# A change to a kernel

A Trainium2 kernel in raw Bass for eight cores. Each change is traced through the code before it is run; then its result is given, and at the end why.

## The inputs

The reference program's inputs, by name, type and shape, before any split over the cores:

~~~text
x: float32 [2, 1024, 256]
cond_1024: float32 [2, 256]
L0_cond_wi: float32 [256, 256]
L0_cond_ni: float32 [256]
L0_cond_wf: float32 [256, 256]
L0_cond_nf: float32 [256]
L0_cond_wg: float32 [256, 256]
L0_cond_ng: float32 [256]
L0_cond_wo: float32 [256, 256]
L0_cond_no_: float32 [256]
L0_cond_gn: float32 [256]
L0_cond_wm1: float32 [2048, 256]
L0_cond_nm1: float32 [256]
L0_cond_wm2: float32 [256, 1024]
L0_cond_nm2: float32 [1024]
L0_cond_wa0: float32 [256, 256]
L0_cond_na0: float32 [256]
L0_cond_wa1: float32 [1792, 256]
L0_cond_na1: float32 [256]
L0_cond_wa2: float32 [256, 896]
L0_cond_na2: float32 [896]
L0_cond_wa3: float32 [1536, 256]
L0_cond_ba3: float32 [1536]
L0_cond_na3: float32 [256]
L0_cond_wr: float32 [1536]
L0_cond_wa4: float32 [1536, 1536]
L0_cond_ba4: float32 [1536]
L0_cond_na4: float32 [1536]
L1_cond_Wqkv: float32 [256, 768]
L1_cond_bqkv: float32 [768]
L1_cond_Wproj: float32 [256, 256]
L1_cond_bproj: float32 [256]
L1_cond_W1: float32 [256, 1024]
L1_cond_b1: float32 [1024]
L1_cond_W2: float32 [1024, 256]
L1_cond_b2: float32 [256]
L1_cond_Wt: float32 [256, 1536]
L1_cond_bt: float32 [1536]
L1_cond_g1: float32 [256]
L1_cond_be1: float32 [256]
L1_cond_g2: float32 [256]
L1_cond_be2: float32 [256]
L2_cond_g1: float32 [256]
L2_cond_w_ada1: float32 [512, 256]
L2_cond_b_ada1: float32 [512]
L2_cond_w_qkv: float32 [768, 256]
L2_cond_b_qkv: float32 [768]
L2_cond_w_proj: float32 [256, 256]
L2_cond_b_proj: float32 [256]
L2_cond_g2: float32 [256]
L2_cond_w_ada2: float32 [512, 256]
L2_cond_b_ada2: float32 [512]
L2_cond_w_fc1: float32 [1024, 256]
L2_cond_b_fc1: float32 [1024]
L2_cond_w_fc2: float32 [256, 1024]
L2_cond_b_fc2: float32 [256]
L3_cond_norm1_w: float32 [256]
L3_cond_film1_w: float32 [256, 512]
L3_cond_film1_b: float32 [512]
L3_cond_q_w: float32 [256, 256]
L3_cond_q_b: float32 [256]
L3_cond_k_w: float32 [256, 256]
L3_cond_k_b: float32 [256]
L3_cond_v_w: float32 [256, 256]
L3_cond_v_b: float32 [256]
L3_cond_proj_w: float32 [256, 256]
L3_cond_proj_b: float32 [256]
L3_cond_norm2_w: float32 [256]
L3_cond_film2_w: float32 [256, 512]
L3_cond_film2_b: float32 [512]
L3_cond_mlp_w1: float32 [256, 1024]
L3_cond_mlp_b1: float32 [1024]
L3_cond_mlp_w2: float32 [1024, 256]
L3_cond_mlp_b2: float32 [256]
~~~

## The kernel

This version passes the check below. Parts that the changes do not touch are left out, as marked.

~~~python
from contextlib import ExitStack
import numpy as np
import concourse.bass as bass
from concourse import mybir
F32 = mybir.dt.float32
BF16 = mybir.dt.bfloat16
ACT = mybir.ActivationFunctionType
ALU = mybir.AluOpType
AX = mybir.AxisListType
NCORES, BATCHES = 8, 2
GROUP = NCORES // BATCHES
P = 128
B, L, D = 1, 1024, 256
# ... lines 14 to 23 left out
H, HD = 16, 16
# ... lines 25 to 28 left out
BANK = 512
MAGIC = 1.5 * 2.0 ** 23
def ranges(items):
    at, out = 0, {}
# ... lines 33 to 77 left out
    def upto(self, n):
        return self.sem, self.base + n
# ... lines 80 to 103 left out
def keep_warm(nc, m, bank, n):
    for _ in range(n):
        nc.tensor.transpose(m.ps[:, bank * BANK:bank * BANK + P], m.ident[:, :], m.ident[:, :])
def over_tiles(row, tiles=CT):
# ... lines 108 to 110 left out
        self.whole, self.at = whole, 0
# ... lines 112 to 129 left out
def condition(nc, m, S, io):
# ... lines 131 to 173 left out
        at, n = VECS[name]
        return io["vecs"][at:at + n].partition_broadcast(B)
    def part(name):
        at, n = ADA[name]
# ... lines 178 to 200 left out
    tail = slice(2 * piece // 3, piece)
    act_tail, dve_tail = slice(2 * piece // 3, 5 * piece // 6), slice(5 * piece // 6, piece)
# ... lines 203 to 206 left out
    with nc.Block() as block:
# ... lines 208 to 269 left out
        def _(act):
# ... lines 271 to 317 left out
            big_sum(0, wa4_in[0], 0, slice(0, piece))
            ints("wa2")
            big_sum(1, wa4_in[1], 1, slice(0, piece))
# ... lines 321 to 323 left out
            big_sum(2, wa4_in[2], 2, slice(0, piece))
# ... lines 325 to 327 left out
            big_sum(3, wa4_in[3], 3, slice(0, piece))
            big_sum(4, wa4_in[4], 4, slice(0, piece))
            big_sum(5, wa4_in[LAST], LAST, slice(0, tail.start))
# ... lines 331 to 603 left out
        at, n = W0_RAW[name], W0[name][1]
        return self.m.arena[:, at:at + n]
    def magnitudes(self, act):
        for n, (i, at) in enumerate(self.parts):
# ... lines 608 to 614 left out
        for n, (i, at) in enumerate(self.parts):
# ... lines 616 to 633 left out
        at, n = W0[name]
# ... lines 635 to 638 left out
class LaterParams:
# ... lines 640 to 645 left out
        two = lambda ap: ap.rearrange("b (i d) -> b i d", i=2)
        at = B * PMAX * D
# ... lines 648 to 655 left out
        at, n = COND[name]
# ... lines 657 to 670 left out
        at, n = COND[f"ada{i + 1}"]
# ... lines 672 to 698 left out
    def product(self, pe, j, bank):
        name, block = self.PARTS[j]
        if name == "Wt":
            x, cols = self.m.cond_cols[:, 1, :], slice(block * BANK, (block + 1) * BANK)
        else:
            x, cols = self.m.cond_cols[:, 0, :], slice(0, BANK)
# ... lines 705 to 735 left out
        at, size = VECS[name]
# ... lines 737 to 767 left out
    at, n = PARAMS[f"L{layer}"]
# ... lines 769 to 779 left out
    at = PARAMS[f"L{layer}"][0]
# ... lines 781 to 785 left out
        at, n = WL[name]
        sp.dma_start(raw[:, at:at + n], io[f"w{layer}"][:, at:at + n]).then_inc(done.sem, 16)
def hgrn_gates(nc, m, S, g, io):
# ... lines 789 to 816 left out
    with nc.Block() as block:
# ... lines 818 to 821 left out
        def _(dve):
# ... lines 823 to 875 left out
            for c in range(CH):
                if c == CH - 1:
                    later.to_ternary(dve)
                tiles = slice(c * CT, (c + 1) * CT)
# ... lines 880 to 900 left out
        def _(pe):
            def turn(c):
# ... lines 903 to 931 left out
            turn(0)
# ... lines 933 to 938 left out
            turn(1)
# ... lines 940 to 984 left out
    a.at = 3 * T * D
# ... lines 986 to 990 left out
    a.at = RAW_AT
# ... lines 992 to 1142 left out
def turn_chunk(nc, m, pe, src, c, rows_there, turned, read, tiles=CT):
# ... lines 1144 to 1148 left out
        bank = (6 + k) * BANK
# ... lines 1150 to 1164 left out
        at = 2 * BANK + t * D
# ... lines 1166 to 1174 left out
        at = 2 * BANK + t * D
# ... lines 1176 to 1180 left out
    at = VECS[{2: "L2_b_proj", 3: "L3_proj_b"}[layer]][0] - VECS[LAYER_ROWS[layer][0]][0]
# ... lines 1182 to 1204 left out
def ternary_mlp(nc, m, S, io, layer):
# ... lines 1206 to 1213 left out
        at, n = table[name]
# ... lines 1215 to 1221 left out
        at = VECS["L2_vb"][0]
# ... lines 1223 to 1259 left out
    with nc.Block() as block:
# ... lines 1261 to 1400 left out
        def _(pool):
# ... lines 1402 to 1428 left out
            def low_piece(i):
                cols = slice(i * qkv_n // QKV_PIECES, (i + 1) * qkv_n // QKV_PIECES)
# ... lines 1431 to 1465 left out
        def _(pe):
# ... lines 1467 to 1482 left out
            def up(i, part):
# ... lines 1484 to 1491 left out
                for j in range(HID // BANK):
                    cols = slice(part * HID + j * BANK, part * HID + (j + 1) * BANK)
# ... lines 1494 to 1660 left out
        a.at = AHEAD_AT
        self.rows, self.dq = a.f32(1, CT, D), a.f32(2, CT)
# ... lines 1663 to 1764 left out
        at, n = WL[name]
# ... lines 1766 to 1772 left out
def attention_rows(nc, m, S, io, layer):
# ... lines 1774 to 1782 left out
    a.at = T * D
    qf = a.f32(4, CW)
    a.at = 2 * T * D + STACK_WORDS
# ... lines 1786 to 1798 left out
    at, n = WL["qkv"]
# ... lines 1800 to 1803 left out
    with nc.Block() as block:
        @block.sync
        def _(sp):
# ... lines 1807 to 1809 left out
            def write_pair(c, pair):
                for half, (src, done) in enumerate(zip(halves, (qk_high, qk_low))):
                    sp.wait_ge(*done.upto(4 * c + 2 * (pair + 1)))
                    sp.dma_start(io["qk"][half, pair::2, :, c * CW:(c + 1) * CW].rearrange("b p n -> p b n"),
                                 src[:, c, pair::2, :]).then_inc(qk_out[pair].sem, 16)
# ... lines 1815 to 1929 left out
                    if dense:
                        act.wait_ge(*qk_mm.upto(4 * c + n + 1))
                        src = m.ps[:, i * BANK:(i + 1) * BANK]
                    else:
                        act.wait_ge(*scaled.upto(4 * c + n + 1))
                        src = qf[:, i, :]
                    nc.scalar.activation(q_high[c][i], src, ACT.Identity, bias=qk_bias[i]).then_inc(qk_high.sem, 1)
                    if n == 1 and c + 1 < CH:
                        turned_rows(c + 1)
                if not dense and c + 1 < CH:
                    scale_rows(c + 1)
        @block.tensor
        def _(pe):
            def turn(c):
                if dense:
                    turn_chunk(nc, m, pe, hf[:, c % 2] if c else first.rows[:, 0], c, first.of(c, film_ready), turned, low_ready)
                    return
                if c:
                    pe.wait_ge(*dq_ready.upto(c))
                    keep_warm(nc, m, 4, 20)
                turn_chunk(nc, m, pe, hf[:, c % 2] if c else first.rows[:, 0], c, first.of(c, film_ready), turned, high_ready)
                pe.wait_ge(*high_ready.upto(2 * (c + 1)))
                for t in range(CT):
                    mm = nc.tensor.matmul(m.ps[:, 6 * BANK + t * P:6 * BANK + (t + 1) * P], dq[:, c % 2, t:t + 1].to_broadcast([P, P]),
                                          m.ident[:, :], start=True, stop=True)
                mm.then_inc(dq_mm.sem, 1)
            def qk_products(c):
                p = c % 2
                pe.wait_ge(*(low_ready if dense else high_ready).upto(2 * (c + 1)))
                for n, i in enumerate(QK_ORDER):
                    if c:
                        pe.wait_ge(*(qk_low if dense else scaled).upto(4 * (c - 1) + n + 1))
                    cols = slice(i * P, (i + 1) * P)
                    if dense:
                        pairs = [(w[j][:, k, cols], (high, low)[l][:, p, k, :]) for k in range(KD) for j, l in ((0, 0), (0, 1), (1, 0))]
                    else:
                        pairs = [(w[0][:, k, cols], high[:, p, k, :]) for k in range(KD)]
                    split_products(nc, m.ps[:, i * BANK:(i + 1) * BANK], pairs).then_inc(qk_mm.sem, 1)
                    if n == (1 if dense else 3) and c + 1 < CH:
                        turn(c + 1)
            def v_products(c):
                p = c % 2
                if c:
                    pe.wait_ge(*v_ready.upto(CT * c))
                cols = slice(2 * D, 3 * D)
                for t in range(CT):
                    toks = slice(t * P, (t + 1) * P)
                    if dense:
                        pairs = [((high, low)[l][:, p, k, toks], w[j][:, k, cols]) for k in range(KD) for j, l in ((0, 0), (0, 1), (1, 0))]
                    else:
                        pairs = [(high[:, p, k, toks], w[0][:, k, cols]) for k in range(KD)]
                    mm = split_products(nc, m.ps[:, 4 * BANK + t * D:4 * BANK + (t + 1) * D], pairs)
                    if t % 2:
                        mm.then_inc(v_mm.sem, 1)
            turn(0)
            for c in range(CH):
                qk_products(c)
            if not dense:
                keep_warm(nc, m, 4, 40)
            for c in range(CH):
                v_products(c)
            keep_warm(nc, m, 6, WARM_ROWS)
    first.close(S)
    S.close(var_ready=CH - 1, rstd_ready=CH - 1, film_ready=CH - 1, turned=2 * CH, high_ready=2 * CH, low_ready=2 * CH if dense else 0, qk_mm=4 * CH,
            qk_high=4 * CH, qk_low=4 * CH, v_mm=2 * CH, v_ready=T, dq_mm=0 if dense else CH, dq_ready=0 if dense else CH,
            scaled=0 if dense else 4 * CH, qk_out0=32 * CH, qk_out1=32 * CH, cols_in=16 if layer == 1 else 0,
            rows_in=ROW_LOADS, film_in=16 * B)
SHIFT = 3 * HD
HALF_ROWS = P // 2
LOADS = 12
TWO_ONES = float(np.array([0x3F803F80], np.uint32).view(np.float32)[0])
AHEAD = TB // CT * (B - 1)
SLOTS = 3
HALF = L // 2
NH = 2 * NG
TQ = HALF // P
UNITS = HG * TQ * 2
STEP_UNITS = UNITS // TB
STEP_ORDER = (("keys", 0), "tile", ("keys", 1), ("values", 0), "tile", "tile", ("values", 1), "tile")
OUT_STEP = 2
# ... lines 2010 to 2017 stand in the diff
    i = h // 2
    return i // (H // HG), i % (H // HG), h % 2
class Stacks:
    def __init__(self, m, S, io):
        a = Arena(m.arena)
        a.at = 2 * T * D
        self.q, self.k = a.bf16(STACKS, HG // 2, L), a.bf16(STACKS, HG // 2, L)
        self.key_words = m.arena[:, 2 * T * D + STACK_WORDS // 2:2 * T * D + STACK_WORDS]
        self.arrived = S(*(f"stack_in{i}" for i in range(STACKS)))
        self.preset, self.first_in = S("preset", "first_in")
        self.io = io
    def load(self, sp, i):
        b, hg, _ = place(2 * i)
        cols = slice(b * L, (b + 1) * L)
        self._queries(sp, i % STACKS, hg, slice(0, L), cols, self.arrived[i % STACKS])
        self._keys(sp, i % STACKS, hg, slice(0, L), cols, self.arrived[i % STACKS])
    def load_first_keys(self, sp, c):
        cols = slice(c * HALF, (c + 1) * HALF)
        self._keys(sp, 0, place(0)[1], cols, cols, self.first_in)
    def load_first_queries(self, sp, c):
        cols = slice(c * HALF, (c + 1) * HALF)
        self._queries(sp, 0, place(0)[1], cols, cols, self.arrived[0] if c else self.first_in)
    def _rows(self, half, blk, hg, odd, cols):
        rows = self.io["qk"][half, blk + hg // 2, 64 * (hg % 2):64 * (hg % 2) + 64, cols]
        return rows.rearrange("(j two p) n -> two p j n", two=2, p=HD)[odd]
    def _queries(self, sp, s, hg, to, cols, arrived):
        for odd in range(2):
            for r, half in enumerate((0, 0, 1)):
                at = HALF_ROWS * odd + r * HD
                sp.dma_start(self.q[at:at + HD, s, :, to], self._rows(half, 0, hg, odd, cols)).then_inc(arrived.sem, 16)
    def _keys(self, sp, s, hg, to, cols, arrived):
        for odd in range(2):
            for r, half in enumerate((0, 1, 0)):
                at = HALF_ROWS * odd + r * HD
                sp.dma_start(self.k[at:at + HD, s, :, to], self._rows(half, 2, hg, odd, cols)).then_inc(arrived.sem, 16)
    def clear(self, pool):
        for odd in range(2):
            pool.memset(self.key_words[HALF_ROWS * odd + 32:HALF_ROWS * (odd + 1), :], TWO_ONES).then_inc(self.preset.sem, 1)
def attention(nc, m, S, io, layer):
    s_mm, maxed, neg_ready, max_turned, max_read = S("s_mm", "maxed", "neg_ready", "max_turned", "max_read")
    row_in = S(*(f"row_in{i}" for i in range(2)))
    st_mm, exped, pv_mm, ot_ready, o_turned, normed, v_copied, ones_set = S(
        "st_mm", "exped", "pv_mm", "ot_ready", "o_turned", "normed", "v_copied", "ones_set")
    w_high, = S("w_high")
    pair_mm, pair_read, qk_out1 = S("pair_mm", "pair_read", "qk_out1")
    negated, = S("negated")
    high_pieces = [(name, WL[name][0] + at, BANK) for name in LATER for at in range(0, WL[name][1], BANK)] if layer == 1 else []
    later_in = dict(zip(LATER, S(*(f"next_in_{n}" for n in LATER))))
    stacks = Stacks(m, S, io)
    stack_in, q_st, k_st = stacks.arrived, stacks.q, stacks.k
    a = Arena(m.arena)
    v = a.f32(T, D)
    o_rows = a.f32(T, D)
    a.at += STACK_WORDS
    v_st = a.f32(2, TB, HG, 32)
    prob = a.f32(SLOTS, HG, HALF)
    o_t = a.f32(2, HALF)
    maxes, neg = a.f32(2, UNITS // 2, 2), a.f32(2, UNITS // 2)
    max_t, first_max_t = a.bf16(2, P), a.bf16(HALF)
    rec = a.f32(2, TQ, HG)
    above = a.f32(FIRST_PAIRS, 2, HALF)
    minus_k = a.bf16(HG // 2, HALF)
    assert a.at <= RAW_AT + WL["proj"][0]
    m.o = o_rows
    scale = HD ** -0.5
    ch = m.dve_chain
    steps = NH * TB
    units = FIRST_UNITS + (NH - 1) * UNITS
    def first_col(pair, odd):
        return (2 * (pair // TQ) + odd) * TQ + pair % TQ
    def unit_at(u):
        if u < FIRST_UNITS:
            return 0, first_col(*divmod(u, 2)), 1
        h, n = divmod(u - FIRST_UNITS, UNITS)
        two, half, odd = n // 4, n // 2 % 2, n % 2
        return h + 1, (2 * (two // TQ) + odd) * TQ + two % TQ, half
    def last_of(h):
        return FIRST_UNITS + h * UNITS
    fills = {step: [] for step in range(-1, steps)}
    done, last_turn = 0, steps
    for step in fills:
        upto = min(FIRST_UNITS + STEP_UNITS * (step + 1) + AHEAD_UNITS, units)
        if step == last_turn:
            fills[step].append(("turn", NH - 1))
        for u in range(done, upto):
            fills[step].append(("unit", u))
            h, n = divmod(u - FIRST_UNITS, UNITS)
            if u >= FIRST_UNITS and n + 1 == (TURN_BEHIND if h else 2):
                fills[step].append(("turn", h))
# ... lines 2107 to 2121 left out
    def shift_row(j):
        return slice(HALF_ROWS * (j % 2) + SHIFT, HALF_ROWS * (j % 2) + SHIFT + 1)
    RING = (0, 1, 7)
    PV_BANK = 6 * BANK
    def ring_bank(x):
        return RING[slot_of[x] % len(RING)] * BANK
    def first_shifts(eng, odd):
        eng.dma_start(q_st[shift_row(odd), 0, :, 0:HALF], first_max_t[odd:HG:2, :]).then_inc(row_in[0].sem, 16)
    with nc.Block() as block:
        @block.sync
        def _(sp):
            def load_maxima(h):
# ... lines 2134 to 2137 left out
                for j in range(HG if h else 0):
                    sp.dma_start(q_st[shift_row(j), s, j // 2, q * HALF:(q + 1) * HALF],
# ... lines 2140 to 2170 left out
                                           v[:, b * TB + t, hg * HG * HD:(hg + 1) * HG * HD].rearrange("p (j d) -> p j d", j=HG))
                    if t < TB - 1:
                        m.pool_chain.mark(ins)
                ins.then_inc(v_copied.sem, 1)
        @block.tensor
        def _(pe):
            def fill(x):
                n, bank = slot_of[x], ring_bank(x)
                if n >= len(RING):
                    what, j = ring[n - len(RING)]
                    pe.wait_ge(*{"unit": maxed, "turn": max_read, "out": normed}[what].upto(j + 1))
                if x[0] == "out":
                    turn_outputs(x[1], bank)
                    return
                if x[0] == "turn":
                    pe.wait_ge(*neg_ready.upto(x[1] + 1))
                    if x[1] == 0:
                        for t in range(TQ):
                            mm = nc.tensor.transpose(m.ps[0:HG, bank + t * P:bank + (t + 1) * P], neg[:, 0, t::TQ], m.ident[:, :])
                        mm.then_inc(max_turned.sem, 1)
                        return
                    nc.tensor.transpose(m.ps[0:HG * TQ, bank:bank + P], neg[:, x[1] % 2, :], m.ident[:, :]).then_inc(max_turned.sem, 1)
                    return
                h, col, half = unit_at(x[1])
                i = h // 2
                if h == 1 and x[1] == last_of(0):
                    pe.wait_ge(*stack_in[0].upto(16 * LOADS // 2))
                if h and h % 2 == 0 and x[1] == last_of(h - 1):
                    pe.wait_ge(*stack_in[i % STACKS].upto(loaded(i % STACKS, i // STACKS + 1)))
                row_scores(h, col, half, bank).then_inc(s_mm.sem, 1)
            def row_scores(h, col, half, bank):
                s, j, q = h // 2 % STACKS, col // TQ, TQ * (h % 2) + col % TQ
                rows = slice(HALF_ROWS * (j % 2), HALF_ROWS * (j % 2) + SHIFT)
                return nc.tensor.matmul(m.ps[:, bank:bank + BANK], q_st[rows, s, j // 2, q * P:(q + 1) * P],
                                        k_st[rows, s, j // 2, half * BANK:(half + 1) * BANK], start=True, stop=True)
            def spread(pair):
                if pair >= 2:
                    pe.wait_ge(*pair_read.upto(pair - 1))
                for n in range(2):
                    if n and pair == 0:
                        pe.wait_ge(*negated.upto(1))
                    for odd in range(2):
                        bank, col = (2 + 2 * (pair % 2) + odd) * BANK, first_col(pair, odd)
                        j, t = divmod(col, TQ)
                        rows = slice(HALF_ROWS * odd, HALF_ROWS * odd + SHIFT)
                        keys = minus_k[rows, j // 2, :] if n else k_st[rows, 0, j // 2, 0:HALF]
                        mm = nc.tensor.matmul(m.ps[:, bank:bank + BANK], q_st[rows, 0, j // 2, t * P:(t + 1) * P], keys,
                                              start=(n == 0), stop=(n == 1))
                mm.then_inc(pair_mm.sem, 1)
            def key_scores(step, r):
                h, t = step // TB, step % TB
                s, q = h // 2 % STACKS, h % 2
                if t == 0 and r == 0:
                    pe.wait_ge(*row_in[q].upto(rows_of(h)))
                if step:
                    pe.wait_ge(*exped.upto(2 * (step - 1) + r + 1))
                for j in (2 * r, 2 * r + 1):
                    bank = (2 + j) * BANK
                    rows = slice(HALF_ROWS * (j % 2), HALF_ROWS * (j % 2) + SHIFT + 1)
                    mm = nc.tensor.matmul(m.ps[:, bank:bank + BANK], k_st[rows, s, r, t * P:(t + 1) * P],
                                          q_st[rows, s, r, q * HALF:(q + 1) * HALF], start=True, stop=True)
                mm.then_inc(st_mm.sem, 1)
            def values(step, r):
                h, t = step // TB, step % TB
                if r == 0:
                    if t == 0:
                        if h % 2 == 0:
                            pe.wait_ge(*v_copied.upto(h // 2 + 1))
                        if h:
                            pe.wait_ge(*ot_ready.upto(h))
                    pe.wait_ge(*exped.upto(2 * step + 2))
                cols = slice(r * HALF // 2, (r + 1) * HALF // 2)
                for j in range(HG):
                    mm = nc.tensor.matmul(m.ps[32 * j:32 * j + 32, PV_BANK + cols.start:PV_BANK + cols.stop], v_st[:, h // 2 % 2, t, j, :],
                                          prob[:, step % SLOTS, j, cols], start=(t == 0 and r == 0), stop=(t == TB - 1 and r == 1))
                if r:
                    mm.then_inc(pv_mm.sem, 1)
            def turn_outputs(h, bank):
                pe.wait_ge(*ot_ready.upto(h + 1))
                for t in range(TQ):
# ... lines 2251 to 2256 stand in the diff
            for what in FIRST_FILLS:
                if what == "pair":
                    spread(pair)
# ... lines 2260 to 2268 stand in the diff
                for what in STEP_ORDER:
                    if what == "tile":
                        if tiles:
                            fill(tiles.pop(0))
                    elif what[0] == "keys":
                        key_scores(step, what[1])
                    elif step:
                        values(step - 1, what[1])
                for x in tiles:
                    fill(x)
            for r in range(2):
                values(steps - 1, r)
            keep_warm(nc, m, 2, WARM_END)
            fill(("out", NH - 1))
        @block.vector
        def _(dve):
            def tile_max(x):
                if x[0] != "unit":
                    return
                u = x[1]
                h, col, half = unit_at(u)
                bank = ring_bank(x)
                dve.wait_ge(*s_mm.upto(u + 1))
                if h == 0:
                    dve.wait_ge(*pair_read.upto(u // 2 + 1))
                    more = above[:, u // 2, u % 2, :]
                    nc.vector.tensor_tensor_reduce(more, m.ps[:, bank:bank + BANK], more, 1.0, LOWEST, ALU.add, ALU.max,
                                                   accum_out=maxes[:, 0, col, 0:1]).then_inc(maxed.sem, 1)
                    return
                nc.vector.tensor_reduce(maxes[:, h % 2, col, half:half + 1], m.ps[:, bank:bank + BANK], AX.X, ALU.max).then_inc(maxed.sem, 1)
                if u == units - 1:
                    negate(h)
                elif h >= 2 and u == last_of(h - 1):
                    negate(h - 1)
            def negate(h):
                dve.wait_ge(*maxed.upto(last_of(h)))
                if h >= 2:
                    dve.wait_ge(*max_turned.upto(h - 1))
                nc.vector.tensor_reduce(neg[:, h % 2, :], maxes[:, h % 2, :, :] if h else maxes[:, 0, :, 0:1], AX.X, ALU.max, negate=True).then_inc(neg_ready.sem, 1)
            def normalize(h):
                b, hg, q = place(h)
                dve.wait_ge(*o_turned.upto(h + 1))
                bank = ring_bank(("out", h))
                src = m.ps[:, bank:bank + BANK].rearrange("p (t j d) -> p t j d", t=TQ, j=HG)
                ch.link(dve, nc.vector.reciprocal(rec[:, q, :, :], src[:, :, :, HD]))
                tile = b * TB + q * TQ
                dst = o_rows[:, tile:tile + TQ, hg * HG * HD:(hg + 1) * HG * HD].rearrange("p t (j d) -> p t j d", j=HG)
                nc.vector.tensor_tensor(dst, src[:, :, :, 0:HD], rec[:, q, :, :].unsqueeze(3).to_broadcast([P, TQ, HG, HD]),
                                        ALU.mult).then_inc(normed.sem, 1)
            dve.wait_ge(*stacks.first_in.upto(16 * 3 * LOADS // 2))
            whole = HALF_ROWS + SHIFT
            nc.vector.tensor_scalar(minus_k[0:whole, :, :], k_st[0:whole, 0, :, HALF:L], -1.0, None, ALU.mult).then_inc(negated.sem, 1)
            for n, x in enumerate(early):
                if n == FIRST_UNITS:
                    negate(0)
                tile_max(x)
            for step in range(steps):
                if step % TB == OUT_STEP + 1 and step > TB:
                    normalize(step // TB - 1)
                for x in fills_of(step):
                    tile_max(x)
                if AHEAD and layer == 2 and step == steps - TB + OUT_STEP + 2:
                    dve.wait_ge(*normed.upto(NH // B))
                    dve.wait_ge(*v_copied.upto(NG // B))
                    for c in range(AHEAD):
                        ch.mark(quantize_outputs(nc, m, dve, c))
            normalize(NH - 1)
        @block.scalar
        def _(act):
            def exps(step):
                for r in range(2):
                    act.wait_ge(*st_mm.upto(2 * step + r + 1))
                    if step >= SLOTS and r == 0:
                        act.wait_ge(*pv_mm.upto(step - SLOTS + 1))
                    nc.scalar.activation(prob[:, step % SLOTS, 2 * r:2 * r + 2, :].rearrange("p j n -> p (j n)"),
                                         m.ps[:, (2 + 2 * r) * BANK:(4 + 2 * r) * BANK], ACT.Exp, scale=scale).then_inc(exped.sem, 1)
            def read_outputs(h):
                act.wait_ge(*pv_mm.upto(TB * (h + 1)))
                if h >= 2:
                    act.wait_ge(*o_turned.upto(h - 1))
                nc.scalar.activation(o_t[:, h % 2, :], m.ps[:, PV_BANK:PV_BANK + HALF], ACT.Copy).then_inc(ot_ready.sem, 1)
            def read_maxima(h):
# ... lines 2351 to 2353 left out
                bank = ring_bank(("turn", h))
                if h == 0:
                    nc.scalar.activation(first_max_t[0:HG, :], m.ps[0:HG, bank:bank + HALF], ACT.Copy).then_inc(max_read.sem, 1)
# ... lines 2357 to 2365 left out
            for pair in range(FIRST_PAIRS):
                act.wait_ge(*pair_mm.upto(pair + 1))
                bank = (2 + 2 * (pair % 2)) * BANK
                nc.scalar.activation(above[:, pair, :, :].rearrange("p j n -> p (j n)"), m.ps[:, bank:bank + L], ACT.Relu).then_inc(pair_read.sem, 1)
            act.wait_ge(*qk_out1.upto(0))
            for x in early:
                if x[0] == "turn":
                    read_maxima(x[1])
            for step in range(steps):
                exps(step)
                for x in fills_of(step):
                    if x[0] == "turn":
# ... lines 2378 to 2384 left out
    S.close(s_mm=units, maxed=units, pair_mm=FIRST_PAIRS, pair_read=FIRST_PAIRS, negated=1, neg_ready=NH, max_turned=NH, max_read=NH, st_mm=2 * steps,
# ... lines 2386 to 2402 left out
def projection(nc, m, S, layer):
# ... lines 2404 to 2406 left out
    at, n = WL["proj"]
    w = [m.w[:, h * WL_COLS + at:h * WL_COLS + at + n].rearrange("p (k n) -> p k n", k=KD) for h in range(2 if dense else 1)]
    a = Arena(m.arena)
    a.at = 2 * T * D
# ... lines 2411 to 2415 left out
    with nc.Block() as block:
        @block.vector
        def _(dve):
# ... lines 2419 to 2427 left out
            def pair_of(c, half):
                t = c * CT + 2 * half
                at = out_bank(c, 2 * half)
                return slice(t, t + 2), m.ps[:, at:at + 2 * D].rearrange("p (t d) -> p t d", t=2)
# ... lines 2432 to 2458 left out
        def _(pool):
            following.root(m, pool)
            for n in range(CT // 2, T // 2):
                tiles = slice(2 * n, 2 * n + 2)
# ... lines 2463 to 2482 left out
        def _(pe):
            def turn(c):
# ... lines 2485 to 2495 left out
            if dense:
                turn(0)
            for c in range(CH):
                if not dense:
                    keep_warm(nc, m, 0, 10 if c else 30)
                    turn(c)
                    keep_warm(nc, m, 0, 8)
                elif c + 1 < CH:
                    turn(c + 1)
                pe.wait_ge(*(low_ready if dense else high_ready).upto(2 * (c + 1)))
                for t in range(CT):
                    toks = slice(t * P, (t + 1) * P)
# ... lines 2508 to 2514 left out
def dense_mlp(nc, m, S, io, layer):
# ... lines 2516 to 2528 left out
        at, n = WL[name]
# ... lines 2530 to 2534 left out
        eps, rows, gate, bias = 1e-5, (4, 5), 6, lambda b: m.param(b, 7)
    else:
        at = VECS["L3_mlp_b2"][0] - VECS[LAYER_ROWS[3][0]][0]
        eps, rows, gate, bias = 1e-6, (2, 3), None, lambda b: m.srow[:, at:at + D]
# ... lines 2539 to 2546 left out
    with nc.Block() as block:
# ... lines 2548 to 2642 left out
        def _(pe):
            def turn(c):
                turn_chunk(nc, m, pe, hf[:, c % 2] if c else first.rows[:, 0], c, first.of(c, film_ready), turned, low_ready)
            def up(c):
                pe.wait_ge(*low_ready.upto(2 * (c + 1)))
                for j in range(KH):
# ... lines 2649 to 2652 left out
                    cols = slice(j * P, (j + 1) * P)
                    pairs = [(w_up[i][:, k, cols], (high, low)[l][:, c % 2, k, :]) for k in range(KD) for i, l in ((0, 0), (0, 1), (1, 0))]
                    split_products(nc, m.ps[:, bank:bank + BANK], pairs).then_inc(up_mm.sem, 1)
            def down(c):
                pe.wait_ge(*hid_low.upto(KH * (c + 1)))
                for t in range(CT):
# ... lines 2659 to 2662 left out
                    toks = slice(t * P, (t + 1) * P)
                    pairs = [((h_high, h_low)[l][:, c % 2, j, toks], w_down[i][:, j, :]) for j in range(KH) for i, l in ((0, 0), (0, 1), (1, 0))]
                    split_products(nc, m.ps[:, at:at + D], pairs).then_inc(out_mm.sem, 1)
            for c in range(CH + 2):
# ... lines 2667 to 2672 left out
                if c < CH:
                    turn(c)
# ... lines 2675 to 2716 left out
def wide_rows(nc, m, S, io):
# ... lines 2718 to 2727 left out
    a.at = WIDE_AT + OT * D
# ... lines 2729 to 2736 left out
        at, n = WL[name]
        return m.w[:, h * WL_COLS + at:h * WL_COLS + at + n]
    def raw_part(name):
        at, n = WL[name]
# ... lines 2741 to 2751 left out
    with nc.Block() as block:
# ... lines 2753 to 2807 left out
        def _(pool):
            def halve_values(c):
                tiles = slice(c * CT, (c + 1) * CT)
# ... lines 2811 to 2842 left out
        def _(pe):
            def turn(c):
                turn_chunk(nc, m, pe, hf[:, c % 2] if c else first.rows[:, 0], c, first.of(c, film_ready), turned, low_ready,
                           CT if c < CH else OT)
            def qk_products(c):
                pe.wait_ge(*low_ready.upto(KD * (c + 1)))
                for k in range(KD):
# ... lines 2850 to 2852 left out
                    cols = slice(i * P, (i + 1) * P)
                    pairs = [(w[j][:, d, cols], (high, low)[l][:, c % 2, d, 0:width(c)]) for d in range(KD) for j, l in ((0, 0), (0, 1), (1, 0))]
                    split_products(nc, qk_part(c, k)[0], pairs).then_inc(qk_mm.sem, 1)
            def v_products(c):
                if c:
                    pe.wait_ge(*v_ready.upto(CT // 2 * c))
                cols = slice(2 * D, 3 * D)
                for t in range(CT):
                    toks = slice(t * P, (t + 1) * P)
# ... lines 2862 to 2865 left out
            turn(0)
            for c in range(CH):
                qk_products(c)
                if c + 1 == CH:
                    turn(CH)
                v_products(c)
                if c + 1 < CH:
                    turn(c + 1)
# ... lines 2874 to 2879 left out
def wide_attention(nc, m, S, layer):
# ... lines 2881 to 2884 left out
    a.at = WIDE_AT
# ... lines 2886 to 2894 left out
    with nc.Block() as block:
        @block.gpsimd
        def _(pool):
            tiles = slice((CH - 1) * CT, CH * CT)
# ... lines 2899 to 2904 left out
        def _(pe):
            def scores(g):
                if g >= 2:
                    pe.wait_ge(*exped.upto(g - 1))
                for half in range(L // BANK):
                    keys = slice(half * BANK, (half + 1) * BANK)
# ... lines 2911 to 2914 left out
            def turn(g):
# ... lines 2916 to 2932 left out
            for g in range(OT + 1):
# ... lines 2934 to 2937 left out
                if g < OT:
                    turn(g)
                    keep_warm(nc, m, 6 + g % 2, 40 if g == 0 else 24)
# ... lines 2941 to 2988 left out
def own_projection(nc, m, S):
    turned, high_ready, low_ready, out_mm = S("turned", "high_ready", "low_ready", "out_mm")
    at, n = WL["proj"]
    w = [m.w[:, h * WL_COLS + at:h * WL_COLS + at + n].rearrange("p (k n) -> p k n", k=KD) for h in range(2)]
    a = Arena(m.arena)
    a.at = WIDE_AT + OT * D
# ... lines 2995 to 2997 left out
    with nc.Block() as block:
# ... lines 2999 to 3015 left out
        def _(pe):
            turn_chunk(nc, m, pe, m.o, 0, None, turned, low_ready, OT)
            keep_warm(nc, m, 0, 10)
            pe.wait_ge(*low_ready.upto(KD))
            for t in range(OT):
                toks = slice(t * P, (t + 1) * P)
# ... lines 3022 to 3025 left out
def own_mlp(nc, m, S):
# ... lines 3027 to 3035 left out
        at, n = WL[name]
# ... lines 3037 to 3040 left out
    at = VECS["L3_mlp_b2"][0] - VECS[LAYER_ROWS[3][0]][0]
# ... lines 3042 to 3044 left out
        bank = j % UP_BANKS * BANK
# ... lines 3046 to 3048 left out
    with nc.Block() as block:
# ... lines 3050 to 3075 left out
        def _(pe):
            def up(j):
                if j >= UP_BANKS:
                    pe.wait_ge(*gelu_ready.upto(j - UP_BANKS + 1))
                cols = slice(j * P, (j + 1) * P)
                pairs = [(w_up[i][:, k, cols], (high, low)[l][:, 0, k, 0:OW]) for k in range(KD) for i, l in PAIRS]
                split_products(nc, up_out(j), pairs).then_inc(up_mm.sem, 1)
            def down(j):
                pe.wait_ge(*hid_low.upto(j + 1))
                for t in range(OT):
                    toks = slice(t * P, (t + 1) * P)
# ... lines 3087 to 3128 left out
        m.ps = ctx.enter_context(nc.psum_tensor("ps", [P, 8 * BANK], F32))
# ... lines 3130 to 3204 left out
~~~

## The check

Each version is built for the chip and then run in the instruction-level simulator with its race detector on. The run must end, and the outputs must be finite and agree with the reference within bounds. A version can fail by a data race, a semaphore race, a deadlock, NaN or inf, wrong values, a read of memory that it has not written, or a refusal by the build. The simulator fills memory that was never written with NaN and refuses most reads of bytes that still belong to an earlier tile. The race detector takes semaphore waits and drains, with what follows from them, as order. Queue order serves between TensorE's matmuls and transposes, except in the row-tile case below; on another engine it does not order a compute instruction's write after an earlier compute instruction's read, whatever the distance. It also counts as data races, when nothing orders them, two engines on one PSUM bank and 32-partition quadrant, reads included; two matmuls from different row tiles of one tiling mode into one bank and quadrant; and two Pool instructions in which different Q7 cores both read or both write the same 16 partitions, the cores being counted from each operand's start partition. A wait on an engine's compute instruction covers its earlier compute instructions. Most reads of SBUF or PSUM bytes last written under another tensor's name are refused, padding included.

## Change 1, to the kernel above

~~~diff
--- before.py
+++ after.py
@@ -2010,8 +2010,8 @@
 FIRST_UNITS = HG * TQ
 FIRST_PAIRS = FIRST_UNITS // 2
 LOWEST = -3.0e38
-WARM_ROWS, WARM_FIRST, WARM_UNIT, WARM_END = 20, 10, 1, 10
-AHEAD_UNITS = 10
+WARM_ROWS, WARM_FIRST, WARM_UNIT, WARM_TURN, WARM_END = 20, 10, 1, 3, 10
+AHEAD_UNITS = 14
 TURN_BEHIND = 4
 FIRST_FILLS = ("pair",) * 2 + ("unit",) + ("unit", "unit", "pair") * (FIRST_PAIRS - 2) + ("unit",) * 3
 def place(h):
@@ -2251,6 +2251,11 @@
                     at = bank + t * P
                     mm = nc.tensor.transpose(m.ps[:, at:at + P], o_t[:, h % 2, t * P:(t + 1) * P], m.ident[:, :])
                 mm.then_inc(o_turned.sem, 1)
+            def warm_halves(n):
+                for _ in range(n):
+                    for odd in range(2):
+                        rows = slice(HALF_ROWS * odd, HALF_ROWS * odd + SHIFT)
+                        nc.tensor.matmul(m.ps[:, PV_BANK:PV_BANK + HALF], q_st[rows, 0, 0, 0:P], k_st[rows, 0, 0, 0:HALF], start=True, stop=True)
             keep_warm(nc, m, PV_BANK // BANK, WARM_FIRST)
             pe.wait_ge(*stacks.first_in.upto(16 * 3 * LOADS // 2))
             tiles, pair = list(early), 0
@@ -2260,9 +2265,13 @@
                     pair += 1
                 else:
                     fill(tiles.pop(0))
+                    if pair == FIRST_PAIRS:
+                        warm_halves(WARM_UNIT)
             for x in tiles:
+                if x[0] == "turn":
+                    warm_halves(WARM_TURN)
                 fill(x)
-                keep_warm(nc, m, PV_BANK // BANK, WARM_UNIT)
+                warm_halves(WARM_UNIT)
             pe.wait_ge(*pair_read.upto(FIRST_PAIRS))
             for step in range(steps):
                 tiles = fills_of(step)
~~~

### Trace

1. The diff, hunk by hunk.
 - Constants: `WARM_TURN` is new (3), and `AHEAD_UNITS` goes from 10 to 14. This touches the `fills` schedule and through it `early`, the ring slots (banks 0, 1, 7), `s_mm`, `maxed`, `neg_ready`, `max_turned`.
 - New PE helper `warm_halves(n)`: 2n matmuls, operands `q_st` and `k_st` of slot 0, output in `PV_BANK` (bank 6), no semaphores.
 - First-fill loop: `warm_halves(WARM_UNIT)` after a unit once `pair == FIRST_PAIRS`.
 - Loop over the remaining `tiles`: three rounds before a turn, one after each tile, in place of `keep_warm` into bank 6.

2. Sizes for the schedule. `key_scores` uses `bank = (2 + j) * BANK` for `j in (2 * r, 2 * r + 1)`, r = 0, 1, so four heads per group fit: HG = 4. L = 1024 gives HALF = 512, TQ = 4, TB = 8 tiles of 128. FIRST_UNITS = 16, FIRST_PAIRS = 8, UNITS = 4·4·2 = 32, STEP_UNITS = 4. `FIRST_FILLS` holds 2 + 6 = 8 pairs and 1 + 12 + 3 = 16 units, which agrees.

3. `AHEAD_UNITS = 14`. At step -1, `upto` = 16 + 0 + 14 = 30, formerly 26. Units 16..29 belong to h = 1 (n = 0..13); turn 0 follows unit 17, where n + 1 = 2. At step 0, `upto` = 34. A middle trip: turn 1 follows unit 51 (h = 2, n = 3), reached at step 5, where 16 + 24 + 14 = 54; formerly step 6. The keys of h = 1 first need the maxima at step 8, so the turn still precedes its use. At the end `min(..., units)` caps the count.

4. Does running further ahead overwrite `maxes` or `neg`? Units of h write `maxes[:, h % 2]`; the next writer of the same half is h + 2. `negate(h - 1)` is called in DVE order on the first unit of h, for h = 2 at u = 48, well before unit 80 of h = 3. `neg` is rewritten behind `max_turned.upto(h - 1)`. The larger lead does not change that relation, since it is set by unit numbers and not by steps.

5. Can the lead make a stack load wait in a circle? The first unit of h = 4 is u = 112. It is reached when 16 + 4(s + 1) + 14 > 112, at s = 20, by which time steps 0..15, h = 0 and 1, have been issued. If stack 2 reused slot 0 after those, there would be no circle. The load's own waits are in lines left out, so nothing further is concluded here.

6. Ring banks. `fill` waits for the consumer of the tile three slots back: `pe.wait_ge(*{"unit": maxed, ...}[what].upto(j + 1))`. The slots follow the order of the fills, so more early tiles merely cycle 0, 1, 7 more often. `warm_halves` does not write these banks.

7. Are the operands of `warm_halves` present? It reads `q_st[rows, 0, 0, 0:P]` and `k_st[rows, 0, 0, 0:HALF]`, rows 0:48 and 64:112. `pe.wait_ge(*stacks.first_in.upto(16 * 3 * LOADS // 2))` stands before the loop. That is 288 = 18 DMAs of 16: six for each of the two halves of the first keys, and six for the first half of the queries. All three pieces are in it, so these bytes are written. Row 48 and row 112, where `first_shifts` puts the shift by DMA, are outside the slices, which end before `SHIFT` = 48.

8. Operand rules. Both operands are bf16 on the same partitions. Stationary is 48 × 128, moving 48 × 512, output [128, 512] fp32 = 2 KiB, exactly bank 6. Legal shapes, the same as in `row_scores`.

9. Does bank 6 clash with another engine? The `values` matmuls first write it at step 1 or later, and `read_outputs` first reads it after `pv_mm` reaches TB. The calls of `warm_halves` all stand before the step loop. `keep_warm(nc, m, PV_BANK // BANK, WARM_FIRST)` writes the bank earlier from the same engine with full-height transposes. No Vector or Scalar access to bank 6 appears in this phase.

10. Do the TensorE writes inside `warm_halves` clash with each other? For n = 1 the stream is:
 - odd = 0: rows 0:48, output `m.ps[:, PV_BANK:PV_BANK + HALF]`;
 - odd = 1: rows 64:112, the same output.
 A contraction over 48 rows does not fit one 32-row strip; it takes the 64-row tile, starting at row 0 for odd = 0 and at row 64 for odd = 1. These are two row tiles of one tiling mode. Both have 128 output columns, so both write all four quadrants of bank 6.

11. Is there an order between the two? No wait and no increment stands in the helper's loop body; only TensorE queue order separates them. The Trainium skill's page "PSUM — Partial Sum Buffer" says that different row tiles are not able to access the same PSUM bank at the same time, that software must synchronise them, and that the measured result is a collision error or silently wrong sums. The check says the same: queue order does not serve across row tiles, and two such matmuls into one bank and quadrant are a data race. That the results are discarded does not help, because the rule concerns the bank access.

12. How do the existing half-height matmuls avoid this? `spread` uses `bank, col = (2 + 2 * (pair % 2) + odd) * BANK`, one bank per `odd`. `key_scores` uses `(2 + j) * BANK`, with j % 2 choosing the rows. `row_scores` takes the next ring bank, and its reuse is behind `maxed`, which the Vector engine increments after `s_mm`. So in each of them the two row tiles either have separate banks or have a semaphore between them. `warm_halves` has neither.

13. When is it first met? In `FIRST_FILLS` the eighth pair comes before the last three units. After the first of these, `pair == FIRST_PAIRS` holds and `warm_halves(1)` issues the two matmuls back to back. Further calls after the next units repeat it, with the odd = 1 matmul of one call also facing the odd = 0 matmul of the next. Before the turn, `warm_halves(3)` issues six in a row. No schedule avoids it.

14. Remaining places. The dropped `keep_warm` was a filler with no semaphore, so no count in `S.close` changes. `units`, `NH` and `steps` do not depend on `AHEAD_UNITS`.

15. Weighing. The ahead change keeps its order relations in the printed lines, the warm operands have arrived, and bank 6 is free of other engines. The certain fault is the pair of matmuls in row tiles 0 and 64 that write the whole of bank 6 with nothing between them, from the first call of `warm_halves`. The forecast is that the race detector reports a PSUM data race between these two TensorE instructions, before any value is compared.

Verdict before the run: it fails with a data race (chance of passing: 4 in 100).

### Result

The version failed with a data race.

~~~text
PsumBankConflict: PSUM bank conflict (core 0): PE WRITE(ps) and the earlier PE WRITE(ps) both use PSUM bank 6, partitions 0-31, and nothing orders them: the earlier instruction is PE instruction #703 and engine PE is only synchronized with PE instructions through #691. PSUM collision: two Tensor Engine matmuls from different row tiles (stationary operands at SBUF partitions 0 and 64, tiling mode 64x128) write the same PSUM bank quadrant (partitions 0-127 and 0-127) without ordering. The PE array runs different row tiles of one tiling mode concurrently; on trn2 this is NRT error 1004 (PSUM_COLLISION) at 4 or more fp32 columns per matmul and silently wrong sums at 1-2 columns.
Prior Instruction I-2592 :  PE Matmult out=[dt.float32@ps_set+3072:[[4096, 128], [1, 512]]] in=[dt.bfloat16@arena_set+14336:[[67200, 48], [1, 512]], dt.bfloat16@arena_set+8192:[[67200, 48], [1, 128]]] start_tensor_calc=True stop_tensor_calc=True tile_size=(64, 128) tile_position=(0, 0) 
Current Instruction I-2593 :  PE Matmult out=[dt.float32@ps_set+3072:[[4096, 128], [1, 512]]] in=[dt.bfloat16@arena_set+4315136:[[67200, 48], [1, 512]], dt.bfloat16@arena_set+4308992:[[67200, 48], [1, 128]]] start_tensor_calc=True stop_tensor_calc=True tile_size=(64, 128) tile_position=(64, 0) 
~~~

## Trying a fix

Trace step 10 found it: I-2592 and I-2593 are the `odd` = 0 and 1 matmuls of `warm_halves`, tile positions (0, 0) and (64, 0), both on bank 6, partitions 0-127. Disjoint quadrants would keep them apart; banks 0, 1, 7 and 2 to 5 serve the ring and `spread`.

~~~diff
--- before.py
+++ after.py
@@ -2256,5 +2256,6 @@
                     for odd in range(2):
                         rows = slice(HALF_ROWS * odd, HALF_ROWS * odd + SHIFT)
-                        nc.tensor.matmul(m.ps[:, PV_BANK:PV_BANK + HALF], q_st[rows, 0, 0, 0:P], k_st[rows, 0, 0, 0:HALF], start=True, stop=True)
+                        nc.tensor.matmul(m.ps[HALF_ROWS * odd:HALF_ROWS * (odd + 1), PV_BANK:PV_BANK + HALF], q_st[rows, 0, 0, 0:HALF_ROWS],
+                                         k_st[rows, 0, 0, 0:HALF], start=True, stop=True)
             keep_warm(nc, m, PV_BANK // BANK, WARM_FIRST)
             pe.wait_ge(*stacks.first_in.upto(16 * 3 * LOADS // 2))
~~~

With 64 stationary columns, row tile 0 writes partitions 0-63 and row tile 64 writes 64-127, in every call, so the two never share a quadrant. The new risk is the 64 by 64 tile at (64, 64), a shape not printed elsewhere. No semaphore count changes, and `values` starts each quadrant afresh. What remains is `AHEAD_UNITS = 14`, whose load waits are partly left out and which the first fault may have hidden. Chance of passing: 84 in 100.

The patched version passed the check.

The run confirms that disjoint quadrants satisfy the race detector and that the 64 by 64 tile at (64, 64) builds; the patched version was not run on a chip. The patch cures the fault and adds no wait. It gives up half of each filler's stationary columns, 64 in place of 128. `AHEAD_UNITS = 14` passed along with it but was not tested alone.

## Why change 1 failed

The rule comes from the Trainium skill's PSUM page and from the check: different row tiles of one mode may not access one bank and quadrant at the same time, and queue order does not separate them. Before the change, the filler after each of the remaining tiles was `keep_warm`, whose full-height transposes use no separate row tiles. The other two places, in the first-fill loop and before a turn, had no filler.

A chip would be harmed too: the skill page measured error 1004 at 4 or more fp32 columns per matmul, and these have 512.

The trace in hindsight. The forecast before the first run was right. Steps 10 and 11 decided it, and step 12 stands: `spread` and `key_scores` give each row tile its own bank, and `fill` reuses a ring bank only after waiting for the reader of the tile three slots back. Step 5 left the stack-load waits open because those lines are left out; the patched version keeps `AHEAD_UNITS = 14`, so its simulator run settles that doubt for the check. Step 2 inferred HG and TB from printed uses, which the results do not contradict.

To carry over. When matmuls on operands of less than full height are added, fillers included, check the start partition of each against its output bank and quadrants: different row tiles of one tiling mode need separate PSUM banks, disjoint quadrants of one bank, or a semaphore wait or drain that orders them, even if nobody reads the result.
